# A change to a kernel

A Trainium2 kernel in raw Bass. Each change is traced through the code before it is run; then its result is given, and at the end why.

## The inputs

From the reference program:

~~~python
kernel_name = 'mk_gnn_resnorm_d2_gnn_r8_48f0ff'
~~~

The reference program's inputs, by name, type and shape:

~~~text
x: float32 [6250, 128]
src: int32 [206250]
dst: int32 [206250]
edge_attr_64: float32 [206250, 64]
L0_gnn_W_pre: float32 [320, 128]
L0_gnn_b_pre: float32 [128]
L0_gnn_W_post1: float32 [1664, 128]
L0_gnn_b_post1: float32 [128]
L0_gnn_W_post2: float32 [128, 128]
L0_gnn_b_post2: float32 [128]
L1_gnn_gcn_w: float32 [128, 128]
L1_gnn_gcn_b: float32 [128]
L1_gnn_gat_w: float32 [128, 256]
L1_gnn_att_src: float32 [2, 128]
L1_gnn_att_dst: float32 [2, 128]
L1_gnn_gat_b: float32 [128]
L1_gnn_ln_gamma: float32 [128]
L1_gnn_ln_beta: float32 [128]
~~~

## The kernel

This version passes the check below. Parts that the changes do not touch are left out, as marked.

~~~python
from contextlib import ExitStack
import concourse.bass as bass
from concourse import mybir
F32 = mybir.dt.float32
BF16 = mybir.dt.bfloat16
I32 = mybir.dt.int32
ALU = mybir.AluOpType
ACT = mybir.ActivationFunctionType
ds = bass.ds
N = 6250
E = 206250
NP = 6400
NB = NP // 128
CH = 512
NCH = (E + CH - 1) // CH
# ... lines 16 to 22 stand in the diff
EPS = 1e-5
GROUPS = [(g * 512, min(512, NP - g * 512)) for g in range((NP + 511) // 512)]
class Entry:
    def __init__(self, i, o):
        self.i, self.o = i, o
    def at(self, n=0):
        return self.i + (self.o + n)
    def slot(self, m):
        return self.o % m
    def uses(self, m, n=0):
        return (self.i + (self.o + m * (1 + n))) // m
    def first(self, m):
        return isinstance(self.i, int) and self.i + self.o < m
def pipeline(eng, T, U, D, stages):
    for i in range(D):
        for lag, f in stages:
            if i >= lag:
                f(Entry(i // U * U, i % U - lag))
    with eng.bass.Fori(D, T, U, engines=bass.OrderedEngineSet([eng.engine])) as i:
        for k in range(U):
            for lag, f in stages:
                f(Entry(i, k - lag))
    for k in range(D):
        for lag, f in stages:
            if k < lag:
                f(Entry(T, k - lag))
class Chain:
    def __init__(self, eng, sem):
        self.eng, self.sem, self.n = eng, sem, 0
# ... lines 52 to 54 left out
    def sync(self):
        self.eng.wait_ge(self.sem, self.n)
# ... lines 57 to 59 left out
def build(nc, d, out, upto=99):
    with ExitStack() as top:
        def sem(name):
            return top.enter_context(nc.semaphore(name))
        def sbt(stack, name, shape, dt=F32):
            return stack.enter_context(nc.sbuf_tensor(name, shape, dt))
        def pst(stack, name, shape, dt=F32):
            return stack.enter_context(nc.psum_tensor(name, shape, dt))
# ... lines 68 to 72 left out
        TBI = dram("TBI", [2 * TMAX], I32)
        TBF = dram("TBF", [TMAX], F32)
        X1D = dram("X1D", [NP, 128])
        XS = dram("XS", [NP, 128])
        TAB = dram("TAB", [NP, 130])
        ADT = dram("ADT", [NP, 2])
        DQ = dram("DQ", [3, NP])
# ... lines 80 to 86 stand in the diff
        ones = sbt(top, "ones", [128, 128])
        dinv = sbt(top, "dinv", [128, NB])
        onesb = sbt(top, "onesb", [128, 128], BF16)
        s_pool = sem("s_pool")
        s_sync = sem("s_sync")
        s_pad = sem("s_pad")
        with ExitStack() as ph:
            xT = acc[:, 0, :]
# ... lines 95 to 97 left out
            dn = sbt(ph, "dn", [128, COLS], I32)
            dp = sbt(ph, "dp", [128, COLS], I32)
            mk = sbt(ph, "mk", [128, COLS], BF16)
            mk2 = sbt(ph, "mk2", [128, COLS], BF16)
            rows = sbt(ph, "rows", [1, 8, NCH + 1])
# ... lines 103 to 113 stand in the diff
            p_idx = sem("p_idx")
            p_row = sem("p_row")
            p_c = sem("p_c")
            p_mm = sem("p_mm")
# ... lines 118 to 123 stand in the diff
            p_rw = sem("p_rw")
            p_msk = sem("p_msk")
            p_tab = sem("p_tab")
            p_fin = sem("p_fin")
            blk = ph.enter_context(nc.Block())
            @blk.sync
            def _(e):
                e.dma_start(wsd[:, 0, :], d["wpre"][0:128, :]).then_inc(p_in, 16)
                e.dma_start(wsd[:, 1, :], d["wpre"][128:256, :]).then_inc(p_in, 16)
                for k in range(2):
                    c = slice(k * NP // 2, (k + 1) * NP // 2)
                    e.dma_start(xT[:, c], d["xT"][:, c]).then_inc(p_x[k], 16)
                    if k == 0:
                        e.wait_ge(p_c, 9)
                        e.dma_start(bpre[0:1, :], d["bpre"].rearrange("(a n) -> a n", a=1)).then_inc(p_in, 16)
                for g in range(NB // 5):
                    e.wait_ge(p_ev, 5 * (g + 1))
                    for t, o in ((Atab, 0), (Btab, 128)):
                        e.dma_start(t[g * 640:(g + 1) * 640, :].rearrange("(b p) f -> p b f", p=128),
                                    stg[:, g % 2, :, o:o + 128]).then_inc(p_out[g % 2], 16)
                e.wait_ge(p_out[0], 16 * 2 * 5)
                e.wait_ge(p_out[1], 16 * 2 * 5)
            @blk.gpsimd
            def _(e):
                e.memset(ident[:, :], 0.0).then_inc(p_c, 1)
                e.wait_ge(p_c, 1)
                e.affine_select(out=ident[:, :], in_=ident[:, :], compare_op=ALU.not_equal, fill=1.0,
                                base=0, pattern=[[-1, 128]], channel_multiplier=1).then_inc(p_c, 1)
                e.memset(ones[:, :], 1.0).then_inc(p_c, 1)
                e.memset(onesb[:, :], 1.0).then_inc(p_c, 1)
                e.iota(iotaW[:, :], pattern=[[1, W]], base=0, channel_multiplier=0,
                       allow_small_or_imprecise_dtypes=True).then_inc(p_c, 1)
                e.iota(cols[:, 5:6], pattern=[[0, 1]], base=0, channel_multiplier=1,
# ... lines 157 to 165 stand in the diff
                e.dma_start(MM[1, :].rearrange("(p t) -> p t", p=128), mk2[:, :]).then_inc(p_fin, 16)
                e.wait_ge(p_tab, 2)
                e.dma_start(TBI.rearrange("(k j p) -> p k j", k=2, p=128), tabi[:, :, :], allow_slow_non_contiguous=True).then_inc(p_fin, 16)
                e.dma_start(TBF.rearrange("(j p) -> p j", p=128), tabf[:, 1, :], allow_slow_non_contiguous=True).then_inc(p_fin, 16)
                e.wait_ge(p_fin, 64)
                e.dma_start(tb[0:1, 0:2 * TMAX], TBI.rearrange("(a n) -> a n", a=1)).then_inc(p_fin, 16)
                e.dma_start(baseF[:, 0:TMAX], TBF.partition_broadcast(128)).then_inc(p_fin, 16)
                e.wait_ge(p_fin, 96)
            @blk.tensor
            def _(e):
                e.wait_ge(p_in, 48)
                e.wait_ge(p_c, 3)
                for b in range(NB):
                    e.wait_ge(p_x[2 * b // NB], 16)
                    if b >= 4:
                        e.wait_ge(p_ev, b - 3)
                    t = pw[b % 4]
                    xb = xT[:, b * 128:(b + 1) * 128]
                    e.matmul(t[:, 0:128], xb, wsd[:, 0, :], start=True, stop=True)
                    e.matmul(t[:, 128:256], xb, wsd[:, 1, :], start=True, stop=False)
                    e.matmul(t[:, 128:256], ones[:, :], bpre[:, :], start=False, stop=True).then_inc(p_mm, 1)
                    if b == 0:
                        e.wait_ge(p_rw, 1)
# ... lines 189 to 194 stand in the diff
                    e.dma_start(rowi[0:1, k, 0:NCH],
                                d["lin"][1:1 + EP].rearrange("(a c b) -> a c b", a=1, b=CH)[:, :, k * (CH - 1)],
                                allow_slow_non_contiguous=True).then_inc(p_row, 16)
                e.dma_start(dn[:, :], d["lin"][1:1 + EP].rearrange("(p t) -> p t", p=128)).then_inc(p_idx, 16)
                e.dma_start(dp[:, :], d["lin"][0:EP].rearrange("(p t) -> p t", p=128)).then_inc(p_idx, 16)
                for b in range(NB):
                    g = b // 5
                    e.wait_ge(p_mm, b + 1)
                    if b % 5 == 0 and g >= 2:
                        e.wait_ge(p_out[g % 2], 32 * (g // 2))
                    e.copy(stg[:, g % 2, b % 5, :], pw[b % 4][:, 0:256]).then_inc(p_ev, 1)
            @blk.vector
            def _(e):
# ... lines 208 to 224 left out
                for k, m in ((0, 2), (1, 3)):
                    o = rowi[0:1, 0, k:k + 1]
                    ch(e.tensor_scalar(o, rows[0:1, 5, NCH - 1:NCH], float(2 ** m - 1), None, ALU.add))
                    ch.sync()
                    ch(e.tensor_scalar(o, o, m, m, ALU.arith_shift_right, ALU.arith_shift_left))
                    ch.sync()
                    ch(e.tensor_scalar(tb[0:1, TK + k:TK + k + 1], o, float(-TLESS), None, ALU.add))
# ... lines 232 to 234 left out
                e.wait_ge(p_c, 8)
                ch(e.tensor_scalar(cols[:, 4:5], cols[:, 5:6], float(W), float(-W), ALU.is_ge, ALU.mult))
                ch.sync()
                ch(e.tensor_tensor(nid[:, :], cols[:, 5:6], cols[:, 4:5], ALU.add))
# ... lines 239 to 245 stand in the diff
                    ch(e.tensor_reduce(cols[:, 0:1], tmp[:, 0, :], mybir.AxisListType.X, ALU.add))
                    ch.sync()
                    ch(e.tensor_scalar(tabf[:, 0, j:j + 1], cols[:, 0:1], -1.0, None, ALU.add))
                    ch.sync()
                    ch(e.tensor_scalar(tmp[:, 0, :], iotaC[:, :], tabf[:, 0, j:j + 1], None, ALU.is_equal))
                    ch.sync()
                    for k in range(2):
                        ch(e.tensor_tensor(tmp[:, 1, :], tmp[:, 0, :], ob[:, k, :], ALU.mult))
                        ch.sync()
                        ch(e.tensor_reduce(cols[:, 1 + k:2 + k], tmp[:, 1, :], mybir.AxisListType.X, ALU.add))
# ... lines 256 to 258 left out
                    ch(e.tensor_scalar(cols[:, 4:5], cols[:, 3:4], float(W), cols[:, 2:3], ALU.mult, ALU.add))
                    ch.sync()
                    ch(e.tensor_scalar(tabf[:, 1, j:j + 1], cols[:, 4:5], float(N), None, ALU.min))
# ... lines 262 to 267 stand in the diff
                ch.sync()
                e.tensor_scalar(mk2[:, :], mk2[:, :], BIG, None, ALU.mult).then_inc(p_msk, 1)
                for b in range(0, NB, 10):
                    e.wait_ge(p_mm, b + 10)
                    ch(e.memset(acc[:, 0, b * 128:(b + 10) * 128], 0.0))
                ch.sync()
                e.wait_ge(p_z, 1)
        if upto < 1:
            return
        phase_l0(nc, d, locals())
        if upto < 2:
            return
        phase_n1(nc, d, locals())
# ... lines 281 to 289 stand in the diff
        phase_n3(nc, d, locals(), out)
def wait(e, s, v):
    if not isinstance(v, int) or v > 0:
        e.wait_ge(s, v)
# ... lines 294 to 296 left out
def kept(e, regs, j):
    return e.snap(regs[j.slot(len(regs))], min_val=0, max_val=N)
def wait_sync(e, s, v, pad):
    e.wait_ge(s, v)
# ... lines 301 to 306 stand in the diff
    return e.value_load(tb[0:1, ds(j.at() + TMAX, 1)], min_val=0, max_val=N)
def phase_l0(nc, d, v):
    sem, sbt, pst = v["sem"], v["sbt"], v["pst"]
    acc, baseF, tb = v["acc"], v["baseF"], v["tb"]
    ident, iotaW, nid, onesb = v["ident"], v["iotaW"], v["nid"], v["onesb"]
    Atab, Btab, MM = v["Atab"], v["Btab"], v["MM"]
    with ExitStack() as ph:
        meta = sbt(ph, "meta", [128, 4, 12], I32)
        ZR = sbt(ph, "ZR", [128, 4, CH])
        WB = sbt(ph, "WB", [128, 4, 128])
        dstb = sbt(ph, "dstb", [128, 4, CH], I32)
        mm2 = sbt(ph, "mm2", [128, 4, 2, CH], BF16)
        G = sbt(ph, "G", [128, 4, 4, 128])
        EE = sbt(ph, "EE", [128, 2, 2, CH])
        oh = sbt(ph, "oh", [128, 4, 4, W])
# ... lines 322 to 324 left out
        iob = sbt(ph, "iob", [128, 2, W])
        ST = sbt(ph, "ST", [128, 2, 2, CH])
        BS = sbt(ph, "BS", [128, 2, 2, CH])
        Z = [pst(ph, f"Z{k}", [128, CH]) for k in range(2)]
        ET = [pst(ph, f"ET{k}", [128, CH]) for k in range(2)]
        S1 = pst(ph, "S1", [128, 512])
        S2 = pst(ph, "S2", [128, 512])
        BK = [pst(ph, f"BK{k}", [128, CH]) for k in range(2)]
# ... lines 333 to 335 left out
        l_mt = [sem(f"l_mt{k}") for k in range(4)]
# ... lines 337 to 339 left out
        l_g = [sem(f"l_g{k}") for k in range(4)]
        s_iob = sem("l_iob")
# ... lines 342 to 357 left out
        s_pool = v["s_pool"]
        s_pad = v["s_pad"]
        s_sync = v["s_sync"]
        blk = ph.enter_context(nc.Block())
        U, D = 4, 8
        @blk.sync
        def _(e):
            for k in range(4):
                e.dma_start(WB[0:64, k, :], d["wpre"][256:320, :]).then_inc(l_we, 16)
            T = load_T(e, tb, 0)
            def loads(j):
# ... lines 369 to 373 left out
                before = 64 * j.uses(4, -1), j.at(-3)
                if not j.first(4):
                    wait_sync(e, l_g[k], before[0], s_sync)
                    wait_sync(e, s_d1, before[1], s_sync)
                e.dma_start(meta[:, k, :], src[0]).then_inc(l_mt[k], 16)
                if not j.first(4):
                    wait_sync(e, s_p1, before[1], s_sync)
# ... lines 381 to 385 left out
        def _(e):
            T = load_T(e, tb, 0)
            def gather(j):
                k = j.slot(4)
                wait(e, l_mt[k], 16 * j.uses(4))
                if not j.first(4):
                    wait(e, s_d2, j.at(-3))
                e.sem_inc(s_pool, 1)
                for s in range(4):
                    e.indirect_dma_start(G[:, k, s, :], None, Atab,
                                         bass.IndirectOffsetOnAxis(ap=meta[:, k, s:s + 1], axis=0)).then_inc(l_g[k], 16)
            pipeline(e, T, U, D, [(0, gather)])
        @blk.vector
        def _(e):
            e.memset(ST[:, :, :, :], 0.0).then_inc(s_i, 1)
            e.wait_ge(s_i, 1)
            T = load_T(e, tb, 0)
            def d1(j):
                k, q = j.slot(4), j.slot(2)
                e.tensor_scalar(iob[:, q, :], iotaW[:, :], baseF[:, ds(j.at(), 1)], None, ALU.add).then_inc(s_iob, 1)
                wait(e, l_db[k], 16 * j.uses(4))
                if not j.first(4):
                    wait(e, s_p1, j.at(-3))
                e.tensor_scalar(ZR[64:128, k, :], dstb[64:128, k, :], baseF[64:128, ds(j.at(), 1)], nid[64:128, 0:1],
                                ALU.subtract, ALU.is_equal).then_inc(s_zr, 1)
                wait(e, l_mt[k], 16 * j.uses(4))
# ... lines 412 to 416 left out
                wait(e, s_iob, j.at(1))
                e.tensor_tensor(oh[:, k, :, :], iob[:, q:q + 1, :].to_broadcast([128, 4, W]),
                                meta[:, k, 4:8].unsqueeze(2).to_broadcast([128, 4, W]),
                                ALU.is_equal).then_inc(s_d1, 1)
            def d2(j):
                wait(e, s_p1, j.at(1))
                wait(e, l_g[j.slot(4)], 64 * j.uses(4))
                if not j.first(2):
                    wait(e, s_p2, j.at(-1))
                e.tensor_tensor(EE[:, j.slot(2), 1, :], Z[j.slot(2)][:, :],
                                G[:, j.slot(4), :, :].rearrange("p s f -> p (s f)"), ALU.add).then_inc(s_d2, 1)
# ... lines 428 to 434 left out
            def d3(j):
                k, q = j.slot(4), j.slot(2)
                wait(e, s_p2t, j.at(1))
                wait(e, l_m[k], 16 * j.uses(4))
# ... lines 439 to 447 left out
            def d4(j, S, n, lo, s_in, s_out, b):
# ... lines 449 to 452 left out
                e.tensor_tensor(a, a, S, ALU.add).then_inc(s_out, 1)
# ... lines 454 to 459 left out
        def _(e):
            T = load_T(e, tb, 0)
# ... lines 462 to 471 left out
            def masks(j):
                c = chunk_of(e, tb, j)
                k = j.slot(4)
                if not j.first(4):
                    wait(e, s_d3, j.at(-3))
                    e.sem_inc(s_pad, 1)
                e.dma_start(mm2[:, k, :, :], MM[:, ds(c * CH, CH)].partition_broadcast(128)).then_inc(l_m[k], 16)
# ... lines 479 to 487 left out
        def _(e):
            e.wait_ge(l_we, 64)
            T = load_T(e, tb, 0)
            def p1(j):
                q, k = j.slot(2), j.slot(4)
                wait(e, s_zr, j.at(1))
                wait(e, l_in[k], 32 * j.uses(4))
                if not j.first(2):
                    wait(e, s_d2, j.at(-1))
                for s in range(4):
                    mm = e.matmul(Z[q][:, s * 128:(s + 1) * 128], ZR[:, k, s * 128:(s + 1) * 128], WB[:, k, :],
                                  start=True, stop=True)
                mm.then_inc(s_p1, 1)
            def p2(j):
# ... lines 502 to 505 left out
                for s in range(4):
                    mm = e.transpose(ET[q][:, s * 128:(s + 1) * 128], EE[:, q, 0, s * 128:(s + 1) * 128], ident[:, :])
                mm.then_inc(s_p2t, 1)
                if not j.first(1):
                    wait(e, s_d4a, j.at())
                for a in range(3):
                    for s in range(4):
                        lhs = EE[:, q, a, s * 128:(s + 1) * 128] if a < 2 else onesb[:, :]
                        rhs = oh[:, k, s, :] if a < 2 else ohb[:, q, s, :]
                        mm = e.matmul(S1[:, a * W:(a + 1) * W], lhs, rhs, start=(s == 0), stop=(s == 3))
                mm.then_inc(s_p2, 1)
            def p3(j):
# ... lines 518 to 521 left out
                for a in range(2):
                    for s in range(4):
                        mm = e.transpose(BK[a][:, s * 128:(s + 1) * 128], ST[:, q, a, s * 128:(s + 1) * 128], ident[:, :])
                mm.then_inc(s_p3, 1)
            def p4(j):
# ... lines 527 to 531 left out
                for a in range(2):
                    for s in range(4):
                        mm = e.matmul(S2[:, a * W:(a + 1) * W], BS[:, q, a, s * 128:(s + 1) * 128], ohl[:, k, s, :],
# ... lines 535 to 542 stand in the diff
def recycle(nc, used):
    with nc.Block() as blk:
        @blk.gpsimd
        def _(e):
            for s in used:
                e.sem_clear(s)
    for s in used:
        nc.release_semaphore(s)
def phase_n1(nc, d, v):
    sbt, pst = v["sbt"], v["pst"]
    used = []
    def sem(name):
        used.append(nc.alloc_semaphore(name=name))
        return used[-1]
    acc, ident, ones, dinv = v["acc"], v["ident"], v["ones"], v["dinv"]
    X1D, XS, DQ, DEG = v["X1D"], v["XS"], v["DQ"], v["DEG"]
    NG = len(GROUPS)
    with ExitStack() as ph:
# ... lines 561 to 581 left out
        TR = [pst(ph, f"TR{k}", [128, 512]) for k in range(2)]
        XT = pst(ph, "XT", [128, 512])
# ... lines 584 to 611 left out
        blk = ph.enter_context(nc.Block())
        def cols(g):
            o, n = GROUPS[g]
            return slice(o, o + n), n, n // 128
        @blk.sync
        def _(e):
            e.dma_start(DEG.rearrange("(a n) -> a n", a=1), acc[0:1, 2, :]).then_inc(s_dg, 16)
# ... lines 619 to 624 left out
            def load(g):
                c, n, _ = cols(g)
                if g >= 3:
                    e.wait_ge(s_h, g - 2)
                e.dma_start(xt[:, g % 3, 0:n], d["xT"][:, c]).then_inc(n_x[g % 3], 16)
                if g >= 3:
                    e.wait_ge(s_d, g - 2)
                if g == 0:
                    e.wait_ge(s_nm, 1)
                    e.dma_start(DQ.rearrange("q (b n) -> b q n", n=128), nm[:, 0:3, :]).then_inc(n_dq, 16)
                    e.wait_ge(n_dq, 16)
                e.dma_start(dq[:, g % 3, :, 0:n], DQ[:, c].partition_broadcast(128)).then_inc(n_q[g % 3], 16)
            def store(g):
                c, n, nb = cols(g)
                e.wait_ge(s_f2, g + 1)
                for t, s in ((X1D, x1), (XS, xs)):
                    e.dma_start(t[c, :].rearrange("(b p) f -> p b f", p=128), s[:, g % 2, 0:nb, :])\
                     .then_inc(n_o[g % 2], 16)
            steps(NG, [(0, load), (5, store)])
            for k in range(2):
                e.wait_ge(n_o[k], 32 * len(range(k, NG, 2)))
        @blk.vector
        def _(e):
# ... lines 648 to 713 left out
            def f1(g):
# ... lines 715 to 725 left out
            def f2(g):
# ... lines 727 to 744 left out
        def _(e):
# ... lines 746 to 769 left out
            def k(g):
                c, n, _ = cols(g)
                e.wait_ge(s_s, g + 1)
                e.copy(acc[:, 0, c], XT[:, 0:n]).then_inc(s_k, 1)
            steps(NG, [(2, h), (4, rs), (6, k), (0, roots)])
        @blk.tensor
        def _(e):
            e.wait_ge(s_dv, 1)
            e.transpose(DG[:, 0:NB], nm[:, 3, :], ident[0:NB, 0:NB]).then_inc(s_tq, 1)
# ... lines 779 to 785 left out
            def r(g):
# ... lines 787 to 791 left out
                for b in range(nb):
                    mm = e.transpose(TR[q][:, b * 128:(b + 1) * 128], rr[:, q, b * 128:(b + 1) * 128], ident[:, :])
                mm.then_inc(s_r, 1)
            def s(g):
# ... lines 796 to 799 left out
                for b in range(nb):
                    mm = e.transpose(XT[:, b * 128:(b + 1) * 128], xs[:, g % 2, b, :], ident[:, :])
                mm.then_inc(s_s, 1)
            def b(g):
# ... lines 804 to 812 left out
                for p, t in ((1, P1[q]), (2, PP[2]), (0, PP[0])):
# ... lines 814 to 817 left out
                    for k in range(4):
                        mm = e.matmul(t[:, 0:n], w1[:, 1 + 4 * p + k, :], agg[k],
                                      start=(p > 0 and k == 0), stop=(k == 3))
                mm.then_inc(s_b, 1)
            steps(NG, [(3, y), (4, r), (6, s), (1, b)])
# ... lines 823 to 910 stand in the diff
        gb = sbt(ph, "gb", [128, 3, 128])
        vv = sbt(ph, "vv", [128, 3, 2])
        tt = sbt(ph, "tt", [128, 2, 4, 128])
        zz = sbt(ph, "zz", [128, 2, 4, 128])
        ts = sbt(ph, "ts", [128, 4, 4, 130])
        adt = sbt(ph, "adt", [128, 4, 4, 2])
        bn = sbt(ph, "bn2", [128, 4, 6])
        mv = sbt(ph, "mv2", [128, 2, 4, 2])
        rs = sbt(ph, "rs2", [128, 2, 4])
        lr = sbt(ph, "lr", [1, 2, 512])
        Q = [pst(ph, f"Q{k}", [128, 512]) for k in range(2)]
# ... lines 922 to 928 stand in the diff
        s_vv = sem("m_vv")
        s_q = sem("m_q")
# ... lines 931 to 938 left out
        s_g = sem("m_g")
        s_v = sem("m_v")
        blk = ph.enter_context(nc.Block())
# ... lines 942 to 947 stand in the diff
            e.dma_start(gwT[:, :, :], d["gatwT"].rearrange("(h c) f -> c h f", h=2)).then_inc(w, 16)
            e.dma_start(at[:, 0, :], d["atts"]).then_inc(w, 16)
# ... lines 950 to 964 stand in the diff
            for h in range(2):
# ... lines 966 to 973 stand in the diff
                    mm = e.matmul(Q[g % 2][:, b * 128:(b + 1) * 128], acc[:, 0, c.start + b * 128:c.start + (b + 1) * 128],
                                  gw[:, :], start=True, stop=True)
                mm.then_inc(s_q, 1)
            def t(g):
# ... lines 978 to 981 left out
                for b in range(nb):
                    mm = e.transpose(HT[:, b * 128:(b + 1) * 128], ts[:, g % 4, b, 0:128], ident[:, :])
                mm.then_inc(s_t, 1)
            def a(g):
# ... lines 986 to 988 left out
                if g >= 1:
                    e.wait_ge(s_g, g)
                for b in range(nb):
                    e.matmul(AB[:, b * 4:b * 4 + 4], acc[:, 1, c.start + b * 128:c.start + (b + 1) * 128],
                             vv[:, 0:2, :].rearrange("p k h -> p (k h)"), start=True, stop=True)
# ... lines 994 to 1010 stand in the diff
                e.wait_ge(s_q, g + 1)
                for b in range(nb):
                    o = c.start // 128 + b
                    ch(e.scalar_tensor_tensor(tt[:, q, b, :], Q[q][:, b * 128:(b + 1) * 128], dinv[:, o:o + 1],
                                              gb[:, 0, :], ALU.mult, ALU.add))
# ... lines 1016 to 1022 left out
                ch(e.tensor_scalar(rs[:, q, 0:nb], mv[:, q, 0:nb, 1], EPS, None, ALU.add))
                ch.raises(s_f1)
            def f2(g):
# ... lines 1026 to 1036 left out
                for b in range(nb):
                    ch(e.scalar_tensor_tensor(zz[:, q, b, :], tt[:, q, b, :], rs[:, q, b:b + 1], gb[:, 2, :],
                                              ALU.mult, ALU.add))
                ch.raises(s_f2)
            def gg(g):
# ... lines 1042 to 1044 left out
                AV = AB[:, 0:4 * nb].rearrange("p (b k) -> p b k", k=4)
                q = g % 4
                if g >= 4:
                    e.wait_ge(s_o[q], 32 * (g // 4))
                ch(e.tensor_copy(ts[:, q, 0:nb, 128:130], AV[:, :, 0:2]))
                ch(e.tensor_copy(adt[:, q, 0:nb, :], AV[:, :, 2:4]))
                e.wait_ge(s_lr, g + 1)
# ... lines 1052 to 1058 stand in the diff
                nb = cols(g)[2]
                e.wait_ge(s_f1, g + 1)
                e.activation(rs[:, g % 2, 0:nb], rs[:, g % 2, 0:nb], ACT.Sqrt).then_inc(s_rs, 1)
            def h(g):
                nb, q = cols(g)[2], g % 2
                e.wait_ge(s_f2, g + 1)
                if g >= 4:
                    e.wait_ge(s_o[g % 4], 32 * (g // 4))
                    e.wait_ge(s_t, g - 3)
                e.activation(ts[:, g % 4, 0:nb, 0:128], zz[:, q, 0:nb, :], ACT.Silu).then_inc(s_h, 1)
            def c1(g):
                c, n, nb = cols(g)
                e.wait_ge(s_t, g + 1)
                for h in range(2):
                    i = e.copy(acc[:, 1 + h, c], HT[:, 0:n])
                i.then_inc(s_c1, 1)
            def scaled(g):
                _, n, _ = cols(g)
                e.wait_ge(s_ab, g + 1)
                if g >= 1:
                    e.wait_ge(s_g, g)
# ... lines 1080 to 1086 stand in the diff
    ident, ones, TAB, ADT = v["ident"], v["ones"], v["TAB"], v["ADT"]
    with ExitStack() as ph:
        meta = sbt(ph, "metat", [128, 8, 12], I32)
        G = sbt(ph, "Gt", [128, 8, 4, 130])
        ad = sbt(ph, "ad", [128, 8, 1])
        iob = sbt(ph, "iobt", [128, 2, W])
# ... lines 1093 to 1109 left out
        l_mt = [sem(f"g_mt{k}") for k in range(8)]
        l_g = [sem(f"g_g{k}") for k in range(8)]
        s_iob = sem("g_iob")
# ... lines 1113 to 1134 left out
        s_pool = v["s_pool"]
        s_sync = v["s_sync"]
        blk = ph.enter_context(nc.Block())
        U, D = 8, 8
        @blk.sync
        def _(e):
            T = load_T(e, tb, 1)
            def load(j):
                k = j.slot(8)
                c, b = chunk_of(e, tb, j), base_of(e, tb, j)
                before = 64 * j.uses(8, -1), j.at(-7)
                if not j.first(8):
                    wait_sync(e, l_g[k], before[0], s_sync)
                    for s in (s_nq, s_a1, s_lt0):
                        wait_sync(e, s, before[1], s_sync)
                e.dma_start(meta[:, k, :], d["meta"][ds(c, 1), :, :].rearrange("a p s -> (a p) s")).then_inc(l_mt[k], 16)
                for h in range(2):
                    e.dma_start(ad[h * W:(h + 1) * W, k, :], ADT[ds(b, W), h:h + 1],
                                allow_slow_non_contiguous=True).then_inc(l_mt[k], 16)
            pipeline(e, T, U, D, [(0, load)])
        @blk.gpsimd
        def _(e):
            T = load_T(e, tb, 1)
            def gather(j):
                k = j.slot(8)
                wait(e, l_mt[k], 48 * j.uses(8))
                if not j.first(8):
                    wait(e, s_t5, j.at(-7))
                e.sem_inc(s_pool, 1)
                for s in range(4):
                    e.indirect_dma_start(G[:, k, s, :], None, TAB,
                                         bass.IndirectOffsetOnAxis(ap=meta[:, k, s:s + 1], axis=0)).then_inc(l_g[k], 16)
            pipeline(e, T, U, D, [(0, gather)])
        @blk.vector
        def _(e):
            e.memset(neg[:, :], -1.0).then_inc(s_i, 1)
            T = load_T(e, tb, 1)
            base = {}
# ... lines 1173 to 1176 left out
            def window(j):
# ... lines 1178 to 1180 left out
                e.tensor_scalar(iob[:, q, :], iotaW[:, :], baseF[:, ds(j.at(), 1)], None, ALU.add).then_inc(s_iob, 1)
            def outside(j):
                k, q = j.slot(8), j.slot(2)
                wait(e, l_mt[k], 48 * j.uses(8))
                wait(e, s_iob, j.at(1))
# ... lines 1186 to 1190 left out
            def masked(j):
                k, q = j.slot(8), j.slot(2)
                wait(e, l_g[k], 64 * j.uses(8))
# ... lines 1194 to 1201 left out
            def highest(j):
                q = j.slot(2)
                wait(e, s_t1, j.at(1))
                e.tensor_reduce(lt[:, q, 0:1], MT[q][:, :], mybir.AxisListType.X, ALU.max).then_inc(s_mx, 1)
# ... lines 1206 to 1245 left out
            def add(j):
                wait(e, s_u1, j.at(1))
                for p, a, o in UD(base[1]):
                    i = e.tensor_tensor(a, a, sr(j, p, o), ALU.add)
                i.then_inc(s_u, 1)
# ... lines 1251 to 1253 left out
        def _(e):
            T = load_T(e, tb, 1)
# ... lines 1256 to 1337 left out
    sem, sbt, pst = v["sem"], v["sbt"], v["pst"]
    acc, ones, X1D = v["acc"], v["ones"], v["X1D"]
    NG = len(GROUPS)
# ... lines 1341 to 1356 left out
        s_o = [sem(f"o_o{k}") for k in range(2)]
        s_mm = sem("o_mm")
# ... lines 1359 to 1365 left out
        blk = ph.enter_context(nc.Block())
        def cols(g):
            o, n = GROUPS[g]
            return slice(o, o + n), n, n // 128
# ... lines 1370 to 1374 left out
            def load(g):
                c, n, nb = cols(g)
                if g >= 2:
                    e.wait_ge(s_y, g - 1)
                e.dma_start(x1[:, g % 2, 0:nb, :], X1D[c, :].rearrange("(b p) f -> p b f", p=128)).then_inc(s_x[g % 2], 16)
            def store(g):
                c, n, nb = cols(g)
                q = g % 2
                e.wait_ge(s_out, g + 1)
                full = (min(c.stop, N) - c.start) // 128
                if full:
                    e.dma_start(out[c.start:c.start + full * 128, :].rearrange("(b p) f -> p b f", p=128),
                                oo[:, q, 0:full, :]).then_inc(s_o[q], 16)
                else:
                    e.dma_start(out[c.start:N, :], oo[0:N - c.start, q, 0, :]).then_inc(s_o[q], 16)
# ... lines 1390 to 1393 left out
        def _(e):
            e.wait_ge(w, 64)
            def mm(g):
                c, n, nb = cols(g)
                q = g % 2
                if g >= 2:
                    e.wait_ge(s_f[0], g - 1)
                if g >= 1:
                    e.wait_ge(s_f[0], g)
                for b in range(nb):
                    cc = slice(c.start + b * 128, c.start + (b + 1) * 128)
                    for h in range(2):
                        e.matmul(H[h][q][:, b * 128:(b + 1) * 128], acc[:, 1 + h, cc], gw[:, h * 128:(h + 1) * 128],
                                 start=True, stop=True)
                        m = e.matmul(DN[:, 2 * b + h:2 * b + h + 1], acc[32:33, 3 + h, cc], ones[32:33, 0:1],
                                     start=True, stop=True)
                m.then_inc(s_mm, 1)
            steps(NG, [(0, mm)])
# ... lines 1412 to 1477 left out
        def _(e):
            def root(k):
                def f(g):
                    nb, q = cols(g)[2], g % 2
                    e.wait_ge(s_f[k], g + 1)
                    e.activation(rs[:, k, q, 0:nb], rs[:, k, q, 0:nb], ACT.Sqrt).then_inc(s_rs[k], 1)
                return f
            def h(g):
                nb, q = cols(g)[2], g % 2
                e.wait_ge(s_z, g + 1)
                e.activation(zz[:, q, 0:nb, :], zz[:, q, 0:nb, :], ACT.Silu).then_inc(s_h, 1)
            steps(NG, [(2, root(1)), (1, h), (0, root(0))])
# ... lines 1490 to 1522 left out
def make(nc, arrays, upto=99):
# ... lines 1524 to 1536 left out
~~~

## The check

Each version is built for the chip and then run in the instruction-level simulator with its race detector on. The run must end, and the outputs must be finite and agree with the reference within bounds. A version can fail by a data race, a semaphore race, a deadlock, NaN or inf, wrong values, a read of memory that it has not written, or a refusal by the build. The simulator fills memory that was never written with NaN and refuses most reads of bytes that still belong to an earlier tile.

## Change 1, to the kernel above

~~~diff
--- before.py
+++ after.py
@@ -16,7 +16,8 @@
 EP = NCH * CH
 COLS = EP // 128
 W = 64
-TMAX = 512
+TMAX = 640
+TJ = TMAX // 128
 TK = 2 * TMAX + 24
 TLESS = 64
 BIG = 1.0e30
@@ -80,7 +81,7 @@
         DEG = dram("DEG", [NP])
         acc = sbt(top, "acc", [128, 5, NP])
         baseF = sbt(top, "baseF", [128, TMAX + 16])
-        tb = sbt(top, "tb", [1, 2 * TMAX + 32], I32)
+        tb = sbt(top, "tb", [1, 2 * TMAX + 64], I32)
         ident = sbt(top, "ident", [128, 128])
         iotaW = sbt(top, "iotaW", [128, W])
         nid = sbt(top, "nid", [128, 1])
@@ -103,11 +104,15 @@
             rowi = sbt(ph, "rowi", [1, 2, NCH + 1], I32)
             ob = sbt(ph, "ob", [128, 2, NCH])
             iotaC = sbt(ph, "iotaC", [128, NCH])
-            tcol = sbt(ph, "tcol", [128, 4])
+            tcol = sbt(ph, "tcol", [128, TJ])
+            ends = sbt(ph, "ends", [128, len(GROUPS) - 1])
+            early = sbt(ph, "early", [128, len(GROUPS) - 1, TJ])
+            seg = sbt(ph, "seg", [1, 4, len(GROUPS)])
+            segi = sbt(ph, "segi", [1, len(GROUPS)], I32)
             tmp = sbt(ph, "tmp", [128, 2, NCH])
             cols = sbt(ph, "cols", [128, 6])
-            tabf = sbt(ph, "tabf", [128, 2, 4])
-            tabi = sbt(ph, "tabi", [128, 2, 4], I32)
+            tabf = sbt(ph, "tabf", [128, 2, TJ])
+            tabi = sbt(ph, "tabi", [128, 2, TJ], I32)
             pw = [pst(ph, f"pw{k}", [128, 512]) for k in range(4)]
             pb = [pst(ph, f"pb{k}", [128, 512]) for k in range(2)]
             p_in = sem("p_in")
@@ -118,6 +123,8 @@
             p_ev = sem("p_ev")
             p_x = [sem("p_x0"), sem("p_x1")]
             p_z = sem("p_z")
+            p_e = sem("p_e")
+            p_es = sem("p_es")
             p_out = [sem("p_out0"), sem("p_out1")]
             p_d = sem("p_d")
             p_bc = sem("p_bc")
@@ -157,9 +164,11 @@
                        allow_small_or_imprecise_dtypes=True).then_inc(p_c, 1)
                 e.iota(iotaC[:, :], pattern=[[1, NCH]], base=0, channel_multiplier=0,
                        allow_small_or_imprecise_dtypes=True).then_inc(p_c, 1)
-                e.iota(tcol[:, :], pattern=[[128, 4]], base=0, channel_multiplier=1,
+                e.iota(tcol[:, :], pattern=[[128, TJ]], base=0, channel_multiplier=1,
                        allow_small_or_imprecise_dtypes=True).then_inc(p_c, 1)
                 e.memset(bpre[:, :], 0.0).then_inc(p_c, 1)
+                e.iota(ends[:, :], pattern=[[512, len(GROUPS) - 1]], base=512, channel_multiplier=0,
+                       allow_small_or_imprecise_dtypes=True).then_inc(p_c, 1)
                 e.memset(acc[:, 1:5, :], 0.0).then_inc(p_z, 1)
                 e.wait_ge(p_msk, 2)
                 e.dma_start(MM[0, :].rearrange("(p t) -> p t", p=128), mk[:, :]).then_inc(p_fin, 16)
@@ -189,6 +198,10 @@
                         for k in range(2):
                             e.matmul(pb[k][:, 0:NCH], ones[0:1, :], rows[0:1, k, 0:NCH],
                                      start=True, stop=True).then_inc(p_bc, 1)
+                    if b == 40:
+                        e.wait_ge(p_e, 1)
+                        e.matmul(pb[0][0:1, 0:(len(GROUPS) - 1) * TJ], ones[:, 0:1],
+                                 early[:, :, :].rearrange("p g j -> p (g j)"), start=True, stop=True).then_inc(p_es, 1)
             @blk.scalar
             def _(e):
                 for k in range(2):
@@ -239,7 +252,7 @@
                 ch(e.tensor_copy(ob[:, 0, :], pb[0][:, 0:NCH]))
                 ch(e.tensor_copy(ob[:, 1, :], pb[1][:, 0:NCH]))
                 ch.sync()
-                for j in range(4):
+                for j in range(TJ):
                     t = tcol[:, j:j + 1]
                     ch(e.tensor_scalar(tmp[:, 0, :], ob[:, 0, :], t, None, ALU.is_le))
                     ch.sync()
@@ -262,6 +275,27 @@
                     ch.sync()
                 e.tensor_copy(tabi[:, :, :], tabf[:, :, :]).then_inc(p_tab, 1)
                 e.engine_nop().then_inc(p_tab, 1)
+                n = len(GROUPS)
+                e.wait_ge(p_c, 10)
+                ch.sync()
+                e.wait_ge(p_tab, 2)
+                e.tensor_tensor(early[:, :, :], tabf[:, 1:2, :].to_broadcast([128, n - 1, TJ]),
+                                ends[:, :].unsqueeze(2).to_broadcast([128, n - 1, TJ]), ALU.is_lt).then_inc(p_e, 1)
+                e.wait_ge(p_es, 1)
+                ch(e.tensor_reduce(seg[0:1, 0, 0:n - 1], pb[0][0:1, 0:(n - 1) * TJ].rearrange("p (g j) -> p g j", g=n - 1),
+                                   mybir.AxisListType.X, ALU.add))
+                ch(e.tensor_copy(seg[0:1, 0, n - 1:n], rows[0:1, 5, NCH - 1:NCH]))
+                ch(e.memset(seg[0:1, 1, :], 4.0))
+                ch.sync()
+                ch(e.tensor_scalar(segi[:, :], seg[0:1, 0, :], 3.0, None, ALU.add))
+                ch.sync()
+                ch(e.tensor_scalar(segi[:, :], segi[:, :], 2, 2, ALU.arith_shift_right, ALU.arith_shift_left))
+                ch.sync()
+                ch(e.tensor_copy(seg[0:1, 2, :], segi[:, :]))
+                ch.sync()
+                ch(e.tensor_tensor_scan(seg[0:1, 3, :], seg[0:1, 1, :], seg[0:1, 2, :], 4.0, ALU.add, ALU.max))
+                ch.sync()
+                ch(e.tensor_scalar(tb[0:1, TK + 2:TK + 2 + n], seg[0:1, 3, :], -4.0, None, ALU.add))
                 e.wait_ge(p_idx, 32)
                 e.tensor_tensor(mk[:, :], dn[:, :], dp[:, :], ALU.is_equal).then_inc(p_msk, 1)
                 ch(e.tensor_tensor(mk2[:, :], dn[:, :], dp[:, :], ALU.not_equal))
@@ -281,9 +315,6 @@
         if upto < 3:
             return
         phase_gcn(nc, d, locals())
-        if upto < 4:
-            return
-        phase_n2(nc, d, locals())
         if upto < 5:
             return
         phase_gat(nc, d, locals())
@@ -301,6 +332,8 @@
     e.sem_inc(pad, 1)
 def load_T(e, tb, k):
     return e.value_load(tb[0:1, TK + k:TK + k + 1], min_val=NCH - TLESS, max_val=TMAX - TLESS) + TLESS
+def load_end(e, tb, g):
+    return e.value_load(tb[0:1, TK + 2 + g:TK + 3 + g], min_val=0, max_val=TMAX - 4) + 4
 def chunk_of(e, tb, j):
     return e.value_load(tb[0:1, ds(j.at(), 1)], min_val=0, max_val=NCH - 1)
 def base_of(e, tb, j):
@@ -535,8 +568,10 @@
                                       start=(s == 0), stop=(s == 3))
                 mm.then_inc(s_p4, 1)
             pipeline(e, T, U, D, [(5, p3), (1, p1), (6, p4), (3, p2)])
-def steps(n, stages):
+def steps(n, stages, before=None):
     for i in range(n + max(lag for lag, _ in stages)):
+        if before is not None and i < n:
+            before(i)
         for lag, f in stages:
             if 0 <= i - lag < n:
                 f(i - lag)
@@ -823,88 +858,16 @@
     recycle(nc, used)
 def phase_gcn(nc, d, v):
     sem, sbt, pst = v["sem"], v["sbt"], v["pst"]
-    acc, baseF, tb, iotaW, XS = v["acc"], v["baseF"], v["tb"], v["iotaW"], v["XS"]
+    acc, ident, ones, dinv = v["acc"], v["ident"], v["ones"], v["dinv"]
+    baseF, tb, iotaW, XS = v["baseF"], v["tb"], v["iotaW"], v["XS"]
+    TAB, ADT = v["TAB"], v["ADT"]
+    NG = len(GROUPS)
     with ExitStack() as ph:
         meta = sbt(ph, "metac", [128, 4, 12], I32)
         G = sbt(ph, "Gc", [128, 4, 4, 128])
         oh = sbt(ph, "ohc", [128, 2, 4, W])
         iob = sbt(ph, "iobc", [128, 2, W])
         S = [pst(ph, f"Sc{k}", [128, 512]) for k in range(2)]
-        l_mt = [sem(f"c_mt{k}") for k in range(4)]
-        l_g = [sem(f"c_g{k}") for k in range(4)]
-        s_iob = sem("c_iob")
-        s_oh = sem("c_oh")
-        s_mm = sem("c_mm")
-        s_acc = sem("c_acc")
-        s_pool = v["s_pool"]
-        s_sync = v["s_sync"]
-        blk = ph.enter_context(nc.Block())
-        U, D = 4, 4
-        @blk.sync
-        def _(e):
-            T = load_T(e, tb, 0)
-            def load(j):
-                k = j.slot(4)
-                c = chunk_of(e, tb, j)
-                before = 64 * j.uses(4, -1), j.at(-3)
-                if not j.first(4):
-                    wait_sync(e, l_g[k], before[0], s_sync)
-                    wait_sync(e, s_oh, before[1], s_sync)
-                e.dma_start(meta[:, k, :], d["meta"][ds(c, 1), :, :].rearrange("a p s -> (a p) s")).then_inc(l_mt[k], 16)
-            pipeline(e, T, U, D, [(0, load)])
-        @blk.gpsimd
-        def _(e):
-            T = load_T(e, tb, 0)
-            def gather(j):
-                k = j.slot(4)
-                wait(e, l_mt[k], 16 * j.uses(4))
-                if not j.first(4):
-                    wait(e, s_mm, j.at(-3))
-                e.sem_inc(s_pool, 1)
-                for s in range(4):
-                    e.indirect_dma_start(G[:, k, s, :], None, XS,
-                                         bass.IndirectOffsetOnAxis(ap=meta[:, k, s:s + 1], axis=0)).then_inc(l_g[k], 16)
-            pipeline(e, T, U, D, [(0, gather)])
-        @blk.vector
-        def _(e):
-            T = load_T(e, tb, 0)
-            def onehot(j):
-                k, q = j.slot(4), j.slot(2)
-                e.tensor_scalar(iob[:, q, :], iotaW[:, :], baseF[:, ds(j.at(), 1)], None, ALU.add).then_inc(s_iob, 1)
-                wait(e, l_mt[k], 16 * j.uses(4))
-                if not j.first(2):
-                    wait(e, s_mm, j.at(-1))
-                wait(e, s_iob, j.at(1))
-                e.tensor_tensor(oh[:, q, :, :], iob[:, q:q + 1, :].to_broadcast([128, 4, W]),
-                                meta[:, k, 4:8].unsqueeze(2).to_broadcast([128, 4, W]),
-                                ALU.is_equal).then_inc(s_oh, 1)
-            def add(j):
-                b = base_of(e, tb, j)
-                wait(e, s_mm, j.at(1))
-                if not j.first(1):
-                    wait(e, s_acc, j.at())
-                a = acc[:, 0, ds(b, W)]
-                e.tensor_tensor(a, a, S[j.slot(2)][:, 0:W], ALU.add).then_inc(s_acc, 1)
-            pipeline(e, T, U, D, [(0, onehot), (1, add)])
-        @blk.tensor
-        def _(e):
-            T = load_T(e, tb, 0)
-            def mm(j):
-                k, q = j.slot(4), j.slot(2)
-                wait(e, s_oh, j.at(1))
-                wait(e, l_g[k], 64 * j.uses(4))
-                if not j.first(2):
-                    wait(e, s_acc, j.at(-1))
-                for s in range(4):
-                    m = e.matmul(S[q][:, 0:W], G[:, k, s, :], oh[:, q, s, :], start=(s == 0), stop=(s == 3))
-                m.then_inc(s_mm, 1)
-            pipeline(e, T, U, D, [(0, mm)])
-def phase_n2(nc, d, v):
-    sem, sbt, pst = v["sem"], v["sbt"], v["pst"]
-    acc, ident, ones, dinv = v["acc"], v["ident"], v["ones"], v["dinv"]
-    TAB, ADT = v["TAB"], v["ADT"]
-    NG = len(GROUPS)
-    with ExitStack() as ph:
         gw = sbt(ph, "gw", [128, 128])
         gwT = sbt(ph, "gwT", [128, 2, 128])
         at = sbt(ph, "at", [128, 2, 2])
@@ -922,7 +885,15 @@
         HT = pst(ph, "HT", [128, 512])
         AB = pst(ph, "AB", [128, 512])
         LR = [pst(ph, f"LR{k}", [128, 512]) for k in range(2)]
-        PV = pst(ph, "PV", [128, 512])
+        PV = AB[:, 500:504]
+        l_mt = [sem(f"c_mt{k}") for k in range(4)]
+        l_g = [sem(f"c_g{k}") for k in range(4)]
+        s_iob = sem("c_iob")
+        s_oh = sem("c_oh")
+        s_mm = sem("c_mm")
+        s_acc = sem("c_acc")
+        s_pool = v["s_pool"]
+        s_sync = v["s_sync"]
         w = sem("m_w")
         s_o = [sem(f"m_o{k}") for k in range(4)]
         s_pv = sem("m_pv")
@@ -942,6 +913,28 @@
         def cols(g):
             o, n = GROUPS[g]
             return slice(o, o + n), n, n // 128
+        def entries(e, ends, f):
+            def run(g):
+                if g == 0:
+                    for o in range(4):
+                        f(Entry(0, o))
+                with e.bass.Fori(ends[g - 1] if g else 4, ends[g], 4, engines=bass.OrderedEngineSet([e.engine])) as i:
+                    for o in range(4):
+                        f(Entry(i, o))
+            return run
+        @blk.gpsimd
+        def _(e):
+            T = load_end(e, tb, NG - 1)
+            def gather(j):
+                k = j.slot(4)
+                wait(e, l_mt[k], 16 * j.uses(4))
+                if not j.first(4):
+                    wait(e, s_mm, j.at(-3))
+                e.sem_inc(s_pool, 1)
+                for s in range(4):
+                    e.indirect_dma_start(G[:, k, s, :], None, XS,
+                                         bass.IndirectOffsetOnAxis(ap=meta[:, k, s:s + 1], axis=0)).then_inc(l_g[k], 16)
+            pipeline(e, T, 4, 4, [(0, gather)])
         @blk.sync
         def _(e):
             e.dma_start(gw[:, :], d["gcnw"]).then_inc(w, 16)
@@ -950,15 +943,16 @@
             e.dma_start(at[:, 1, :], d["attd"]).then_inc(w, 16)
             for k, t in enumerate(("gcnb", "gamma", "beta")):
                 e.dma_start(gb[:, k, :], d[t].partition_broadcast(128)).then_inc(w, 16)
-            def store(g):
-                c, n, nb = cols(g)
-                q = g % 4
-                e.wait_ge(s_g, g + 1)
-                e.dma_start(TAB[c, :].rearrange("(b p) f -> p b f", p=128), ts[:, q, 0:nb, :]).then_inc(s_o[q], 16)
-                e.dma_start(ADT[c, :].rearrange("(b p) f -> p b f", p=128), adt[:, q, 0:nb, :]).then_inc(s_o[q], 16)
-            steps(NG, [(0, store)])
-            for k in range(4):
-                e.wait_ge(s_o[k], 32 * len(range(k, NG, 4)))
+            T = load_end(e, tb, NG - 1)
+            def load(j):
+                k = j.slot(4)
+                c = chunk_of(e, tb, j)
+                before = 64 * j.uses(4, -1), j.at(-3)
+                if not j.first(4):
+                    wait_sync(e, l_g[k], before[0], s_sync)
+                    wait_sync(e, s_oh, before[1], s_sync)
+                e.dma_start(meta[:, k, :], d["meta"][ds(c, 1), :, :].rearrange("a p s -> (a p) s")).then_inc(l_mt[k], 16)
+            pipeline(e, T, 4, 4, [(0, load)])
         @blk.tensor
         def _(e):
             e.wait_ge(w, 112)
@@ -966,8 +960,19 @@
                 for k in range(2):
                     mm = e.matmul(PV[:, 2 * k + h:2 * k + h + 1], gwT[:, h, :], at[:, k, h:h + 1], start=True, stop=True)
             mm.then_inc(s_pv, 1)
+            ends = [load_end(e, tb, g) for g in range(NG)]
+            def mm(j):
+                k, q = j.slot(4), j.slot(2)
+                wait(e, s_oh, j.at(1))
+                wait(e, l_g[k], 64 * j.uses(4))
+                if not j.first(2):
+                    wait(e, s_acc, j.at(-1))
+                for s in range(4):
+                    m = e.matmul(S[q][:, 0:W], G[:, k, s, :], oh[:, q, s, :], start=(s == 0), stop=(s == 3))
+                m.then_inc(s_mm, 1)
             def q(g):
                 c, n, nb = cols(g)
+                e.wait_ge(s_acc, ends[g])
                 if g >= 2:
                     e.wait_ge(s_f1, g - 1)
                 for b in range(nb):
@@ -994,17 +999,38 @@
                 for h in range(2):
                     mm = e.matmul(LR[h][0:1, 0:n], vv[:, 2, h:h + 1], acc[:, 1, c], start=True, stop=True)
                 mm.then_inc(s_ab, 1)
-            steps(NG, [(0, q), (2, t), (3, a)])
+            steps(NG, [(0, q), (2, t), (3, a)], entries(e, ends, mm))
         @blk.vector
         def _(e):
             ch = Chain(e, s_v)
             e.wait_ge(w, 112)
             ch(e.memset(acc[32:33, 3:5, :], 1.0))
             e.wait_ge(s_pv, 1)
-            ch(e.tensor_copy(vv[:, 0:2, :].rearrange("p k h -> p (k h)"), PV[:, 0:4]))
+            ch(e.tensor_copy(vv[:, 0:2, :].rearrange("p k h -> p (k h)"), PV[:, :]))
             ch.sync()
             ch(e.tensor_tensor(vv[:, 2, :], vv[:, 0, :], vv[:, 1, :], ALU.add))
             ch.raises(s_vv)
+            ends = [load_end(e, tb, g) for g in range(NG)]
+            def onehot(j):
+                k, q = j.slot(4), j.slot(2)
+                e.tensor_scalar(iob[:, q, :], iotaW[:, :], baseF[:, ds(j.at(), 1)], None, ALU.add).then_inc(s_iob, 1)
+                wait(e, l_mt[k], 16 * j.uses(4))
+                if not j.first(2):
+                    wait(e, s_mm, j.at(-1))
+                wait(e, s_iob, j.at(1))
+                e.tensor_tensor(oh[:, q, :, :], iob[:, q:q + 1, :].to_broadcast([128, 4, W]),
+                                meta[:, k, 4:8].unsqueeze(2).to_broadcast([128, 4, W]),
+                                ALU.is_equal).then_inc(s_oh, 1)
+            def add(j):
+                b = base_of(e, tb, j)
+                wait(e, s_mm, j.at(1))
+                if not j.first(1):
+                    wait(e, s_acc, j.at())
+                a = acc[:, 0, ds(b, W)]
+                e.tensor_tensor(a, a, S[j.slot(2)][:, 0:W], ALU.add).then_inc(s_acc, 1)
+            def entry(j):
+                onehot(j)
+                add(j)
             def f1(g):
                 c, n, nb = cols(g)
                 q = g % 2
@@ -1052,7 +1078,7 @@
                 for h in range(2):
                     ch(e.tensor_tensor(acc[0:1, 3 + h, c], lr[0:1, h, 0:n], LR[h][0:1, 0:n], ALU.max))
                 ch.raises(s_g)
-            steps(NG, [(1, f2), (0, f1), (3, gg)])
+            steps(NG, [(1, f2), (0, f1), (3, gg)], entries(e, ends, entry))
         @blk.scalar
         def _(e):
             def r(g):
@@ -1080,7 +1106,15 @@
                 for h in range(2):
                     i = e.mul(lr[0:1, h, 0:n], LR[h][0:1, 0:n], 0.2)
                 i.then_inc(s_lr, 1)
-            steps(NG, [(2, c1), (1, h), (0, r), (3, scaled)])
+            def store(g):
+                c, n, nb = cols(g)
+                q = g % 4
+                e.wait_ge(s_g, g + 1)
+                e.dma_start(TAB[c, :].rearrange("(b p) f -> p b f", p=128), ts[:, q, 0:nb, :]).then_inc(s_o[q], 16)
+                e.dma_start(ADT[c, :].rearrange("(b p) f -> p b f", p=128), adt[:, q, 0:nb, :]).then_inc(s_o[q], 16)
+            steps(NG, [(4, store), (2, c1), (1, h), (0, r), (3, scaled)])
+            for k in range(4):
+                e.wait_ge(s_o[k], 32 * len(range(k, NG, 4)))
 def phase_gat(nc, d, v):
     sem, sbt, pst = v["sem"], v["sbt"], v["pst"]
     acc, baseF, tb, iotaW = v["acc"], v["baseF"], v["tb"], v["iotaW"]
~~~

### Trace

1. Hunks in order.
- `TMAX` 512→640, new `TJ`=5; `tb` grows to 2*640+64=1344 ints.
- Prelude: `tcol`, `tabf`, `tabi` take width 5; new `ends`, `early`, `seg`, `segi`; semaphores `p_e`, `p_es`; a tenth `p_c` increment.
- TensorE gets a matmul into `pb[0]` at b==40. VectorE builds 13 segment ends into `tb[TK+2:TK+15]`.
- `phase_n2` goes; `load_end` and the `before` hook of `steps` arrive.
- `phase_gcn` holds both phases: `PV` is now `AB[:, 500:504]`, the entry loops split into 13 `Fori` loops on TensorE and VectorE, gather on GpSimd, `load` on sync, and `store` moves to ScalarE with lag 4.

2. Space. PSUM in `phase_gcn`: S 2, Q 2, HT 1, AB 1, LR 2 = 8 banks, exactly full. SBUF at top: acc 128000, baseF 2624, tb 5376, others about 1740, so about 137.7 KB. The merged phase adds G 8192, ts 8320, tt, zz and lr 4096 each, oh 2048 and small tiles, about 35 KB; this is far below the 208 KiB usable. The prelude adds roughly 56 KB and fits. In `phase_l0` the growth is 1664 bytes and some tiles are left out, so that total cannot be formed.

3. Table widths. `TBI` has 1280 elements as `(k j p)` with k=2, p=128, so j=5, matching `tabi` [128,2,5]. `TBF` gives j=5 too. `TK`=1304 and the new slots end at 1319, below 1344. The gpsimd DMA writes `tb[0:1280]`, disjoint from them. `base_of` can reach about 640+643, inside 1344, and `baseF` has 656 columns.

4. `p_c` count. ident 1, select 2, ones 3, onesb 4, iotaW 5, cols 6, iotaC 7, tcol 8, bpre 9, ends 10. Vector `wait_ge(p_c, 8)` still covers tcol, sync `wait_ge(p_c, 9)` covers bpre, and the new `wait_ge(p_c, 10)` covers `ends`. `ends` precedes the long `acc` memset and waits for nothing. Could `ends` finish before bpre and meet the 9? The Trainium skill says the cores of GpSimd are not held together between instructions, but an instruction's completion needs all eight cores, each of which takes its instructions in order; the increments therefore follow the order.

5. Matmul at b==40. It waits `p_e`, raised after the `ob` copies from `pb[0]` were synced, so the overwrite is ordered. lhsT `ones[:, 0:1]` and rhs [128,60] give [1,60] in one bank. Does it close a cycle? The printed VectorE code before `p_e` needs `p_c`, the b==0 broadcast and `p_tab`, which VectorE raises itself. Its `p_mm` waits come after `p_es`. No printed cycle.

6. Contents of the ends. Bases are first node plus 64k, and they do not decrease since `lin` is sorted by destination. `early` counts bases below 512(g+1). Do table entries past the total count as early? They take the last chunk with larger k and are clipped to N=6250, above 6144, so they do not. The last value is the total from `rows[0:1, 5, NCH-1:NCH]`, the same source as T.

7. Rounding and scan. +3, shift right 2, shift left 2 gives a multiple of 4, exact in fp32. The scan from 4.0 with add 4 then max gives end0 ≥ 8 and each end at least 4 above the last, so every `Fori` has a trip. A count of 42 becomes 44; stored 40, loaded +4. The forced minimum at g=12 is the end before it plus 4; the last group adds several entries, so the last end is likely the rounded total. The dependent vector steps have `ch.sync()` between them. The slots in `tb` are read only after this block, and a final `ch.sync()` covers the write.

8. Entry arithmetic. Starts are 4 or ends, all multiples of 4, so `slot(4)`=o%4 and `slot(2)`=o%2 are right across loops. First trip i=4,o=0: `wait(s_mm, 3)` on VectorE, gather waits `s_mm` ≥ 1, meta waits 16*2. GpSimd and sync run 0..3 and then 4..T with T the last end, the same number of entries.

9. Entry handshake. VectorE now does `onehot(j)` then `add(j)`; `add` waits `s_mm` ≥ j+1, TensorE `mm(j)` waits `s_oh` ≥ j+1, raised just before, and `s_acc` ≥ j-1. No cycle. `iob[q]` of j-2 was read by a tensor_tensor whose finish raised `s_oh`, needed by `mm(j-2)`, needed by `add(j-2)`. `add` also waits `s_acc` ≥ j, which orders overlapping windows.

10. Does `q(g)` read `acc[:, 0, c]` while VectorE adds? `e.wait_ge(s_acc, ends[g])` covers every base below 512(g+1). An entry with index ≥ ends[g] has base ≥ 512(g+1), so later adds touch columns above c. For g=0 columns 0:512 are read, and the next adds start at 512 or higher. A window such as 500:564 belongs to the finished set. Group 12 waits for all entries; the highest write, 6250+64=6314, stays below 6400.

11. PV inside AB. The four PV matmuls finish with `s_pv`, then VectorE copies them to `vv` and raises `s_vv`. `a(g)` writes columns 0:16 and reads `vv`; its head is left out. TensorE reaches `a(0)` at step 3 only after waiting for `s_acc` ≥ ends[0], and those adds come after the PV copy, which `ch.sync()` has completed. This also rules out a bank collision on AB.

12. Cross-engine steps. VectorE at step i: entries i, f2(i-1), f1(i), gg(i-3). TensorE: entries i, q(i), t(i-2), a(i-3). t(i-2) needs h(i-2), from scalar step i-1 and f2(i-2) at vector step i-1; both precede. gg(i-3) needs a(i-3) and scaled(i-3), same step, neither needing later vector work in the printed lines.

13. Moved stores. Scalar step i begins with store(i-4), waiting `s_g` ≥ i-3, i.e. gg(i-4) at vector step i-1. That needs a(i-4) at TensorE step i-1 and scaled(i-4) at scalar step i-1, both earlier. h(4), scalar step 5, waits `s_o[0]` ≥ 32; store(0) was issued at scalar step 4. gg(4), vector step 7, waits the same. The last, store(12), is at step 16 and the loop has 17 steps. Final counts: k=0 has four groups, 128. ScalarE is HWDGE, so the queue is legal. Is `ts[0:128]` complete when stored? h → s_h → t → c1 → a → gg → `s_g` closes it.

14. Names. TensorE uses `mm` as an instruction, then `def mm(j)`; `mm.then_inc(s_pv, 1)` comes before the redefinition, and the later ones are local. One gpsimd body exists.

15. Builder limits. TensorE and VectorE hold 13 loaded ends, and a `Fori` now starts from a register. The Trainium skill does not say how many registers an engine has, and the prelude needs two more semaphores. This is the remaining risk, without a printed line that fails.

16. Weighing. No ordering or value fault was found. The riskiest new access is the TensorE read of `acc[:, 0, c]` beside running adds; `e.wait_ge(s_acc, ends[g])`, with sorted bases and the `is_lt` count, closes it. The forecast is that the version passes, with a build refusal over registers or semaphores as the leading alternative.

Verdict before the run: it passes the check (chance of passing: 79 in 100).

### Result

The version passed the check.

## Why change 1 passed

A near version deadlocked:

~~~text
DeadlockException: Deadlock detected!
simulate(): machine quiescent with 8 timeline(s) still parked — deadlock:
  Core 0: DVE waits for ACT, ACT waits for SP, SP waits for DVE.
  The program has branches, so an instruction said to be still to come may never run.
  Core 0: DVE is stuck at I-8061 (TensorTensor, kernel.py:1088): m_lr (Sem217) is 2 and must be >= 3. ACT I-9614 (Activation, kernel.py:1116) would add 1, but comes 7 instructions after I-9607, where ACT is stuck; 10 more instructions would add to it.
[cut]
~~~

From that version to this one:

~~~diff
--- before.py
+++ after.py
@@ -954,13 +954,4 @@
                 e.dma_start(meta[:, k, :], d["meta"][ds(c, 1), :, :].rearrange("a p s -> (a p) s")).then_inc(l_mt[k], 16)
             pipeline(e, T, 4, 4, [(0, load)])
-            def store(g):
-                c, n, nb = cols(g)
-                q = g % 4
-                e.wait_ge(s_g, g + 1)
-                e.dma_start(TAB[c, :].rearrange("(b p) f -> p b f", p=128), ts[:, q, 0:nb, :]).then_inc(s_o[q], 16)
-                e.dma_start(ADT[c, :].rearrange("(b p) f -> p b f", p=128), adt[:, q, 0:nb, :]).then_inc(s_o[q], 16)
-            steps(NG, [(0, store)])
-            for k in range(4):
-                e.wait_ge(s_o[k], 32 * len(range(k, NG, 4)))
         @blk.tensor
         def _(e):
@@ -1116,5 +1107,13 @@
                     i = e.mul(lr[0:1, h, 0:n], LR[h][0:1, 0:n], 0.2)
                 i.then_inc(s_lr, 1)
-            steps(NG, [(2, c1), (1, h), (0, r), (3, scaled)])
+            def store(g):
+                c, n, nb = cols(g)
+                q = g % 4
+                e.wait_ge(s_g, g + 1)
+                e.dma_start(TAB[c, :].rearrange("(b p) f -> p b f", p=128), ts[:, q, 0:nb, :]).then_inc(s_o[q], 16)
+                e.dma_start(ADT[c, :].rearrange("(b p) f -> p b f", p=128), adt[:, q, 0:nb, :]).then_inc(s_o[q], 16)
+            steps(NG, [(4, store), (2, c1), (1, h), (0, r), (3, scaled)])
+            for k in range(4):
+                e.wait_ge(s_o[k], 32 * len(range(k, NG, 4)))
 def phase_gat(nc, d, v):
     sem, sbt, pst = v["sem"], v["sbt"], v["pst"]
~~~

It holds because the table stores no longer stand behind the loads in one program. The queue order in the code decides this, and the near version's message shows the failure.

In that version sync ran `pipeline(e, T, 4, 4, [(0, load)])` for all entries and then `steps(NG, [(0, store)])`. A load waits for `s_oh`, but VectorE reaches later groups' entries only after `gg` of earlier groups. With four slots, `h(4)` waits for `s_o[0]` ≥ 32, which only `store(0)` raises.

The message fits. `m_lr` is 2 and must be 3, so VectorE is in `gg(2)` at step 5. ScalarE is stuck before `scaled(2)` and waits for SP. The printed ScalarE wait that SP serves is the one on `s_o` in `h`, so this is `h(4)`, which comes after `c1(3)` and before `scaled(2)` in step 5. SP waits for DVE, likely in a load on `s_oh`; its exact wait is cut.

Now `steps(NG, [(4, store), (2, c1), (1, h), (0, r), (3, scaled)])` issues `store(0)` at ScalarE step 4, before `h(4)`. It needs `gg(0)` from VectorE step 3, which needs only `a(0)` and `scaled(0)` of step 3. Sync is left with loads alone, and no load stands in front of a store.

On a chip. No chip run of this version is shown, and a pass in the simulator leaves that open.

The trace in hindsight. The forecast was right. Step 13 decided it: it places `store(0)` at ScalarE step 4 and `h(4)` at step 5, with 17 steps and a final 128 on `s_o[0]`. Step 12 supplies the order among the engines. 

Step 6 rests on left-out lines for the repeated last chunk, steps 5 and 11 partly on left-out heads. Step 15 was an open doubt about registers and semaphores; the build settles it. The pass also settles, for the simulator, the read of `acc[:, 0, c]` beside running adds. The trace did not say why the stores could not have stayed on sync.

To carry over. When two phases are merged and one engine's queue takes both a long load loop and the stores that free slots, check whether the loads wait for work that itself waits for those stores. Then find the step at which each store is issued and compare it with the first wait for its slot.
